# A change to a kernel

A Trainium2 kernel in raw Bass. Each change is traced through the code before it is run; then its result is given, and at the end why.

## The kernel

This version passes the check below. Parts that the changes do not touch are left out, as marked.

~~~python
from contextlib import ExitStack
import numpy as np
import concourse.bass as bass
from concourse import mybir
F32 = mybir.dt.float32
F16 = mybir.dt.float16
ALU = mybir.AluOpType
ACT = mybir.ActivationFunctionType
AX = mybir.AxisListType
P = 128
EPS = 1e-5
H = 16
# ... lines 13 to 17 left out
        self.engine, self.sem, self.n = engine, sem, 0
# ... lines 19 to 26 left out
def perceiver_kernel(nc, d, out):
    _, N_TOK, D = d["x"].shape
    _, M, C = d["ctx_768"].shape
# ... lines 30 to 33 left out
    NT = M // P
    CH = 7
    NCH = NT // CH
    assert NT % CH == 0
    CW = CH * C
    MAXC = 448
    MAXB = 2
    CLEN = CH * P
    assert CLEN == MAXB * MAXC
    CB = C - P
    NF, NF1 = F0 // P, F1 // P
    with ExitStack() as ctx:
# ... lines 46 to 54 left out
        spare = q_all[:, 3:5, :].rearrange("p a b -> p (a b)")
# ... lines 56 to 65 left out
        wv16 = sb("wv16", [P, 4, 1024], F16)
        v16 = sb("v16", [P, 2 * 8 * 130], F16)
        cp = wv16[:, 0:2, :].rearrange("p a n -> p (a n)").bitcast(F32).rearrange("p (k n) -> p k n", k=4)
        W = sb("W", [P, 15680], F32)
# ... lines 70 to 84 left out
        ps = ctx.enter_context(nc.psum_tensor("ps", [P, 8, 512], F32))
        ps_row = ps[:, :, :].rearrange("p b n -> p (b n)")
        col_in = att[:, 0:P]
        def dram(name, shape, dt=F16):
            return nc.dram_tensor(name, shape, dt, kind="Internal").ap()
        bk_scaled = small[:, 234:236]
        quarter, ones32 = small[:, 48:50], small[:, 64:96]
        ld_x, ld_bias, ld_w, ld_w2, st_out = (sem(n) for n in ("ld_x", "ld_bias", "ld_w", "ld_w2", "st_out"))
# ... lines 93 to 95 left out
        ld_cp = sem("ld_cp")
# ... lines 97 to 101 left out
        st_val, ld_val = ([sem(f"{name}{n}") for n in range(k)] for name, k in (("st_val", 2), ("ld_val", 3)))
        st_hi, st_low = ([sem(f"st_{part}{n}") for n in range(3)] for part in ("hi", "low"))
# ... lines 104 to 109 left out
        dve_own, pool_own = sem("dve_own"), sem("pool_own")
# ... lines 111 to 122 left out
        max_scored, max_reduced, max_copied, max_merged, maxima_made, shift_made, shift_turned, rows_made = (
            sem(n) for n in ("max_scored", "max_reduced", "max_copied", "max_merged", "maxima_made", "shift_made",
# ... lines 125 to 129 left out
        values0_summed, values0_out = sem("values0_summed"), sem("values0_out")
# ... lines 131 to 136 left out
        tail_blank, cp_blank = sem("tail_blank"), sem("cp_blank")
# ... lines 138 to 160 left out
        L0, L1 = XA(), XA()
        L0.n, L0.dh, L0.hp, L0.inner = 0, 16, 8, 256
        L0.wq, L0.wk, L0.wv = W[:, 0:512], W[:, 512:1024], W[:, 1024:1536]
        L0.wk16 = wv16[:, :, 256:512]
        L0.wv_low = wv16[:, 3, 0:256], wv16[:, 3, 512:768]
        L0.running = W[:, 5568:7360].bitcast(F16).rearrange("p (h k) -> p h k", h=H // 4)
        L0.k_parts = [W[:, 9152 + 448 * n:9152 + 448 * (n + 1)].bitcast(F16) for n in range(6)]
        L0.copied = [p16_flat[:, n * CLEN:(n + 1) * CLEN] for n in range(3)]
        L0.dram = dram("keys0_hi", (256, M)), dram("keys0_low", (256, M))
        L0.apart, L0.shift_rows = 4, (slice(32, 64), slice(96, 128))
        L1.n, L1.dh, L1.hp, L1.inner = 1, 64, 2, 1024
        L1.wq, L1.wk = stage[:, 0:2048], stage[:, 2048:4096]
        L1.wv, L1.wo = stage[:, 0:2048], stage[:, 2048:4096]
        L1.wv_low = wv16[:, 3, :], q_max[:, 0:1024]
# ... lines 175 to 179 left out
        L1.dram = dram("keys1_hi", (1024, M)), dram("keys1_low", (1024, M))
        L1.apart, L1.shift_rows = 1, slice(64, 96)
        L0.merge_after, L1.merge_after = 2, 1
# ... lines 183 to 187 left out
        L0.k0, L1.k0 = 0, L0.nB
        L0.ng, L1.ng = 1, 2
# ... lines 190 to 195 left out
        L0.gw, L1.gw = 256, 512
        L1.vw, L1.per_bank = 2 * L1.dh + 2, 3
        QUERIES = (1, 2)
        W1_OFF, W2_OFF, CA_OFF = 7616, 8640, 9664
# ... lines 200 to 290 left out
        def n_max(L, c, h):
            if L is L0:
                return c * L.hp + 2 * (h % L.apart) + h // L.apart + 1
            return NCH * L0.hp + L.place[c, h // L.hp] * L.hp + h % 2 + 1
        def k_part(L, b, part):
            return L.k_parts[2 * ((L.k0 + b) % 3) + part]
        def part_stores(L, c, g=0):
            last = L.k0 + L.place[c, (g + 1) * (L.nI // L.ng) - 1]
            return [16 * ((last - n) // 3 + 1) for n in range(3)]
        def turn_left(L, i, bank):
# ... lines 301 to 305 left out
            if kind == "keys":
                return [(keys_low, L.k0 + n + 1)]
            if kind == "values":
                return [(values0_out, 4 * n + h + 1)]
            if is_direct(L, h):
                left = [(max_reduced, N_RED[L.n, n, h])]
                return left + [(max_copied, N_COP[L.n, n, h - L.apart])] if L is L1 else left
            return [(max_copied, N_COP[L.n, n, h])]
        KW0_HOMES = stage[:, 0:3584], W[:, 1536:5120]
        KW0 = [r[:, 1792 * k:1792 * (k + 1)].bitcast(F16).rearrange("p (s k) -> p s k", s=4)
# ... lines 316 to 327 stand in the diff
        late_keys = [W[:, CLEN // 2 * n:CLEN // 2 * (n + 1)].bitcast(F16) for n in range(3)]
        late_parts = W[:, 5120:5120 + G0 * 2 * NCH].rearrange("p (h c) -> p h c", h=G0)
        LATE_BANKS = 4, 5, T0_BANK
        PASS_AT = 0, NT, NT + NT // 2, 2 * NT
        UNITS0 = PASS_AT[3]
        def pass_of(i):
# ... lines 334 to 337 left out
        def slots_of(a):
            return slice(0, 4) if a == 0 else slice(a - 1, 4, 2)
        def of_eight(region, a):
            return region if a == 0 else region.rearrange("p (k r) -> p k r", k=2)[:, :, 2 * (a - 1):2 * a]
        def heads0(region, a):
            return of_eight(region[:, G0 * min(a, 1):G0 * (min(a, 1) + 1)], a)
# ... lines 344 to 358 left out
        def late_upto(p, place):
            return min(-(-len(LATE) * (LATE_PLACES * p + place + 1) // (LATE_PLACES * (PASS_AT[2] // 2 - 3))), len(LATE))
        def bank0(i):
            return i % 2 * 2 if i < PASS_AT[2] else (4, 2, 0)[(i - PASS_AT[2]) % 3]
        def p_place(h):
            return h % 2 * 4 + h // 2
        def scored0(n):
            a, c = n // NCH, n % NCH
            return PASS_AT[a] + ((c + 1) * CH if a == 0 else -(-(c + 1) * CH // 2))
        def weighed0(n):
            return -(-scored0(n) // 2)
# ... lines 370 to 377 stand in the diff
        def s_bank(i):
            return ps[:, i % 3, :]
        def v_bank(i):
            return ps[:, 3 + i % 2, 0:L1.gw]
        def act_copies(i):
            return i % 2 == 1 or i < SECOND_SHIFT or i == NT
# ... lines 384 to 386 left out
        def n_scored1(g, t, j):
            return 2 * NT + (g * NT + t) * 2 + j + 1
        RAW1 = W[:, 14864:15254], W[:, 15254:15644], att[:, 512:772]
# ... lines 390 to 399 left out
        E0_VALUES = W[:, 11200:13248], W[:, 13248:15296]
        E0_KEYS = W[:, 0:2048], W[:, 2048:4096]
        E0_PROBS = W[:, 4096:6144], p16_flat.bitcast(F32)
        EXPERT0 = 2 * (E0_STAGE, E0_VALUES, E0_KEYS, E0_PROBS)
        F1W = 2 * F1
        def raw1(e, n):
            if e < 6:
                return (ctxT_a_hi, ctxT_a_lo, ctxT_b)[n][:, 2 * F1W * e:2 * F1W * (e + 1)].bitcast(F32)
            return W[:, F1W * (3 * (e - 6) + n):F1W * (3 * (e - 6) + n + 1)]
# ... lines 409 to 452 left out
        def sync(sp):
            def load_blocks(s, region, src):
                a, n = src.shape[0] // P, src.shape[1]
                sp.dma_start(by_rows(region, a, n), src.rearrange("(a p) n -> p a n", p=P)).then_inc(s, 16)
            def load_split(s, region, src):
                n = src.shape[1]
                sp.dma_start(region[:, 0:n], src[0:P, :]).then_inc(s, 16)
                sp.dma_start(region[0:CB, n:2 * n], src[P:C, :]).then_inc(s, 16)
# ... lines 461 to 466 left out
            def store_keys(L, b):
# ... lines 468 to 471 left out
                sp.dma_start(L.dram[0][rows, ks], k_part(L, b, 0)).then_inc(st_hi[n % 3], 16)
                sp.wait_ge(keys_low, n + 1)
                sp.dma_start(L.dram[1][rows, ks], k_part(L, b, 1)).then_inc(st_low[n % 3], 16)
            def wait_stores(L, c, g=0):
                for n, value in enumerate(part_stores(L, c, g)):
                    sp.wait_ge(st_hi[n], value)
                    sp.wait_ge(st_low[n], value)
            def load_keys0(n):
                g, c, own = min(n // NCH, 1), n % NCH, slots_of(n // NCH)
                wait_stores(L0, c)
                if n >= 4:
                    sp.wait_ge(scored, scored0(n - 4))
                for part, off in ((0, 0), (1, 16), (0, 48)):
                    src = L0.dram[part][g * P:(g + 1) * P, c * CLEN:(c + 1) * CLEN].rearrange(
                        "(s j p) k -> j p s k", j=2, p=16)
                    for j in range(2):
                        r = 64 * j + off
                        sp.dma_start(KW0[n % 4][r:r + 16, own, :], src[j][:, own, :]).then_inc(ld_group[n % 4], 16)
            def store_q0():
                sp.wait_ge(q_hi, 2)
                for dst, part in zip(q_dram, (q_part, q_rest)):
                    sp.dma_start(dst.rearrange("(g p) q -> p g q", p=P), part).then_inc(st_q, 16)
            def load_q0():
                sp.wait_ge(st_q, 32)
                for part, off in ((0, 0), (0, 16), (1, 48)):
                    src = q_dram[part].rearrange("(a j p) q -> j p a q", j=2, p=16)
                    for j in range(2):
                        r = 64 * j + off
                        sp.dma_start(q_one[r:r + 16, 0:1024].rearrange("p (a q) -> p a q", a=8),
                                     src[j]).then_inc(ld_q, 16)
            def load_late(m):
                c = m % NCH
                sp.wait_ge(st_hi[(2 * c + 1) % 3], 16 * ((2 * c + 1) // 3 + 1))
                if m >= 3:
                    sp.wait_ge(late_scored, LATE_PER_CHUNK * (m - 2))
                sp.dma_start(late_keys[m % 3], L0.dram[0][P:2 * P, c * CLEN:(c + 1) * CLEN]).then_inc(ld_late[m % 3], 16)
            def store_values(c):
                for u, own in enumerate((slice(0, 4 * VT0), slice(4 * VT0, VROW))):
# ... lines 510 to 521 stand in the diff
                if n >= 2:
                    sp.wait_ge(scored, n_scored1((n - 2) // NCH, ((n - 2) % NCH + 1) * CH - 1, 1))
                else:
                    sp.wait_ge(max_merged, len(N_MRG))
                both, hi = KW1[n % 2]
                ks, rows = slice(c * CLEN, (c + 1) * CLEN), slice(g * 512, (g + 1) * 512)
                hi_rows = hi[0:64, :, :]
                for dst, part in ((both[0:64, :, :], 0), (both[64:P, :, :], 1), (hi_rows, 0)):
                    src = L1.dram[part][rows, ks].rearrange("(h p) k -> p h k", p=64)
                    if n == 1 and dst is hi_rows:
                        sp.wait_ge(maxima_made, 5)
                    sp.dma_start(dst, src).then_inc(ld_keys[n % 2], 16)
# ... lines 534 to 536 left out
            load_blocks(ld_w, L0.wq, d["L0_xattn_Wq"])
# ... lines 538 to 546 left out
            load_split(ld_wv, L0.wv, d["L0_xattn_Wv"])
            load_chunk(2)
            load_chunk(3)
            for c in range(NCH):
                for i in range(L0.nI):
                    store_keys(L0, c * L0.nI + i)
                if c + 4 < NCH:
                    load_chunk(c + 4)
                if c == NCH - 1:
# ... lines 556 to 562 stand in the diff
                    store_q0()
                if c == 3:
                    load_q0()
                if c in (4, 5, 6):
                    load_values0(c - 4)
                if c in (7, 8, 9):
                    if c == 7:
                        sp.wait_ge(q_projected, 2)
                        sp.wait_ge(wv_made, 1)
                    load_late(c - 7)
            sp.wait_ge(tail_blank, 1)
            for name, lo, w in (("L0_xattn_b2", 0, D), ("L0_attn_c_attn_b", 2 * D, D), ("L0_attn_c_proj_b", 0, D),
                                ("L1_xattn_bo", 0, D), ("L0_ffn_bg", 0, NE)):
                sp.dma_start(bias_rows[BR[name]:BR[name] + 1, 0:w],
# ... lines 577 to 599 stand in the diff
            load_expert0(0)
            load_expert0(2)
            sp.wait_ge(weighed, NT)
            load_expert0(1)
            load_expert0(3)
            for e in range(4):
                sp.wait_ge(hid_summed, 2 * (e + 1))
                load_blocks(ld_exp0[e + 4], EXPERT0[e + 4][0], d["L0_ffn_W1"][e + 4])
                sp.wait_ge(w2_split, e + 1)
                load_blocks(ld_exp0[e + 4], EXPERT0[e + 4][1], d["L0_ffn_W2"][e + 4])
            sp.wait_ge(exp_summed, 5)
            load_blocks(ld_w, L1.wq, d["L1_xattn_Wq"])
# ... lines 612 to 614 left out
            load_split(ld_wv, L1.wv, d["L1_xattn_Wv"])
            load_blocks(ld_w2, L1.wo, d["L1_xattn_Wo"])
            def load_part1(e, n):
                name = ("L1_ffn_kernel_gating_EDF", "L1_ffn_kernel_up_EDF", "L1_ffn_kernel_down_EFD")[n]
                load_blocks(ld_exp1[e], raw1(e, n), d[name][e])
            for b in range(L1.nB):
                store_keys(L1, b)
                if 0 <= b - EARLY < 24:
# ... lines 623 to 625 left out
                    both, hi = KW1[0]
                    dst = (both[0:64, h, :], both[64:P, h, :], hi[0:64, h, :])[part]
                    sp.dma_start(dst, L1.dram[part % 2][h * 64:(h + 1) * 64, 0:CLEN]).then_inc(ld_keys[0], 16)
            load_keys1(1)
            wait_stores(L1, NCH - 1, 1)
            load_blocks(ld_bias, W[:, 14336:14848], d["L1_attn_W"])
            load_blocks(ld_bias, W[:, 14848:14864], d["L1_ffn_router_kernel_DE"])
            for n in range(2, 2 * NCH):
                load_keys1(n)
                for e, u in LOADS1.get(n - NCH, ()):
                    sp.wait_ge(values_summed, NT + chunks_used(e) * CH)
                    load_part1(e, u)
            sp.wait_ge(scored, n_scored1(1, (NCH - 1) * CH - 1, 1))
# ... lines 639 to 641 left out
            sp.wait_ge(values_summed, 2 * NT)
            for u in range(3):
                load_part1(5, u)
            sp.wait_ge(exp_added, 2 * NE)
            sp.dma_start(out[0], x[:, :]).then_inc(st_out, 16)
            sp.wait_ge(st_out, 16)
        def gpsimd(pool):
            settle = Settle(pool, pool_own)
            def rsqrt_var(k):
# ... lines 651 to 665 stand in the diff
            pool.memset(ident[:, :], 0.0)
            pool.memset(causal[:, :], 0.0)
            pool.memset(minus_half[:, :], -0.5)
            pool.memset(head16[:, :], 1.0)
            settle(pool.memset(lower[:, :, :], 1.0))
            pool.affine_select(out=ident[:, :], in_=ident[:, :], compare_op=ALU.not_equal, fill=1.0, base=0,
# ... lines 672 to 681 left out
            pool.memset(wv16[CB:P, 3, 0:256].bitcast(F32), 0.0)
            pool.memset(wv16[0:CB, 3, 512:768].bitcast(F32), 0.0).then_inc(rows_blank, 1)
            pool.wait_ge(rows_blank, 1)
            rsqrt_var(0)
            pool.wait_ge(ld_wk0, 32)
            split_weights16(L0.wk, L0.wk16, 256, L0.wk16[CB:P, 3, :]).then_inc(wk_made, 1)
            pool.wait_ge(wk_made, 1)
            pool.wait_ge(cols_made, 1)
            bk = CL["L0_xattn_bk"]
# ... lines 691 to 700 stand in the diff
                whole = ctx32[c % 3].rearrange("p (t c) -> p t c", t=CH)
                pool.wait_ge(ld_ctx[c % 3], 16 * (c // 3 + 1))
                pool.wait_ge(ctx_hi_cast, c + 1)
                pool.wait_ge(ctx_split, c)
                for t in range(CH):
                    ins = pool.tensor_tensor(ctx16[c % 4][:, t, C:2 * C], whole[:, t, :], ctx16[c % 4][:, t, 0:C],
                                             ALU.subtract)
# ... lines 708 to 718 left out
            pool.memset(q_two[CB:P, :].bitcast(F32), 0.0).then_inc(rows_blank, 1)
# ... lines 720 to 725 left out
            pool.memset(KW1[0][1][CB:P, :, :].rearrange("p h k -> p (h k)").bitcast(F32), VS16).then_inc(keys_const, 1)
            pool.wait_ge(keys_const, 2)
            pool.wait_ge(q_hi, 4)
            hi, both = (t.rearrange("p (i j q) -> p i j q", i=8, j=2) for t in (q_max, q_one))
            for j in range(2):
                rows = slice(64 * j, 64 * (j + 1))
                settle(pool.tensor_copy(both[0:CB, :, j, :], hi[rows, :, j, :]))
# ... lines 733 to 747 left out
            pool.tensor_copy(q_max[CB:P, 0:1024], wv16[0:CB, 3, :]).then_inc(low_placed, 1)
            pool.wait_ge(low_placed, 1)
            pool.wait_ge(maxima_made, 5)
            pool.memset(KW1[1][1][CB:P, :, :].rearrange("p h k -> p (h k)").bitcast(F32), VS16).then_inc(keys_const, 1)
            pool.wait_ge(keys_const, 3)
            for e in range(SPLIT):
                pool.wait_ge(ld_exp1[e], 48)
                for n in range(3):
# ... lines 756 to 758 left out
                    pool.tensor_tensor(low, raw, hi, ALU.subtract).then_inc(w1_split, 1)
# ... lines 760 to 762 left out
        def tensor(pe):
# ... lines 764 to 772 left out
            def project_q(L):
                wq = by_rows(L.wq, 2, L.inner)
                pe.wait_ge(ld_w, PROJ_IN[L.n])
                pe.wait_ge(ln_made, 1 if L is L0 else 4)
# ... lines 777 to 782 left out
            def turn_ab(c, bank, hi_left):
                c16 = ctx16[c % 4]
                hi, b = (ps[:, bank + n, :].bitcast(F16) for n in range(2))
# ... lines 786 to 797 left out
            def turn_lo(c, bank):
                lo = ps[:, bank, :].bitcast(F16)
                for t in range(CH):
                    ins = pe.transpose(lo[:, t * P:(t + 1) * P], ctx16[c % 4][:, t, C:C + P], ident16[:, :])
                ins.then_inc(lo_turned, 1)
            def project_keys(L, b, bank):
                c, i = L.blocks[b]
                ws = slice(i * P, (i + 1) * P)
                pe.wait_ge(wk_made, L.n + 1)
                if L is L0 and i == 0:
# ... lines 808 to 811 left out
                for n, (k0, k1) in enumerate(banks):
                    ks = slice(c * CLEN + k0, c * CLEN + k1)
# ... lines 814 to 818 left out
                for n, (k0, k1) in enumerate(banks):
                    rows = slice(n * CB, (n + 1) * CB)
# ... lines 821 to 823 left out
            def value_products(o, k, wv_low, vs):
                ks = slice(k * P, (k + 1) * P)
                mm(o, ctxT_a_hi[:, ks], wv16[:, 0, vs], True, False)
                mm(o, ctxT_a_hi[:, ks], wv16[:, 1, vs], False, False)
                mm(o, ctxT_a_lo[:, ks], wv16[:, 0, vs], False, False)
                mm(o, ctxT_b[:, ks], wv16[:, 2, vs], False, False)
                return mm(o, ctxT_b[:, ks], wv_low[half_of(k % CH)][:, vs], False, True)
# ... lines 831 to 840 stand in the diff
                pe.wait_ge(keys_hi, 2 * c + 1)
                for r in range(4):
                    rows, h = slice(32 * r, 32 * (r + 1)), 2 * r + e
                    ins = mm(ps[:, banks[r // 2] + r % 2, 0:MAXC], q_max[rows, h * P:(h + 1) * P],
                             k_part(L0, 2 * c, 0)[rows, n * MAXC:(n + 1) * MAXC], True, True)
                    if r % 2:
                        ins.then_inc(max_scored, 1)
            def score_pair(L, c, h, banks):
                b = L.place[c, h // L.hp]
                pe.wait_ge(keys_hi, L.k0 + b + 1)
                for n in range(MAXB):
                    for j in range(2):
                        rows, hj = slice(64 * j, 64 * (j + 1)), h + j * L.apart
# ... lines 854 to 861 left out
            def first_pass(L):
                for i, (kind, n, h) in enumerate(TURNS[L.n]):
# ... lines 864 to 884 left out
                    elif is_direct(L, h):
                        if n == 0:
                            pe.wait_ge(q_hi, 1 if L is L0 else 4)
# ... lines 888 to 895 left out
                if L is L0:
# ... lines 897 to 899 left out
                    pe.wait_ge(values0_out, 4 * NCH)
                    turn_shift0(O0_BANK)
            def score0(i):
# ... lines 903 to 905 left out
                elif i >= 2:
# ... lines 907 to 910 left out
                for k, t in enumerate(tiles_of(i)):
                    n = a * NCH + t // CH
                    if t % CH == 0:
                        pe.wait_ge(ld_group[n % 4], 96 * (n // 4 + 1))
                    own = slice(t % CH * P, (t % CH + 1) * P)
                    for m, s in enumerate(slots):
                        for j in range(2):
                            rows, place, heads = slice(64 * j, 64 * (j + 1)), 2 * k + m, 4 * min(a, 1) + s
                            ins = mm(ps[:, bank + j, place * P:(place + 1) * P], KW0[n % 4][rows, s, own],
                                     q_one[rows, heads * P:(heads + 1) * P], True, True)
                ins.then_inc(scored, 1)
            def weigh_all(i):
                n, t = i // CH, i
                pe.wait_ge(exped, i + 1)
                if t % CH == 0:
                    pe.wait_ge(ld_val[n % 3], 16 * (n // 3 + 1))
# ... lines 927 to 933 stand in the diff
                return ins
            def weigh_half(a, i):
                pe.wait_ge(exped, i + 1)
                for k, t in enumerate(tiles_of(i)):
                    n = a * NCH + t // CH
# ... lines 939 to 946 stand in the diff
                return ins
            def score_late(j):
                if j >= 3:
                    pe.wait_ge(*late_left(j - 3))
                if j == TURN_LATE:
# ... lines 952 to 958 left out
                rows = slice(64 * (h // 4), 64 * (h // 4 + 1))
                mm(ps[:, LATE_BANKS[j % 3], 0:MAXC], q_max[rows, (G0 + h) * P:(G0 + h + 1) * P],
                   late_keys[m % 3][rows, half * MAXC:(half + 1) * MAXC], True, True).then_inc(late_scored, 1)
            def attend0():
# ... lines 963 to 966 left out
                for p in range(UNITS0 // 2 + 1):
                    for place in range(2):
                        while done < late_upto(p, place):
                            score_late(done)
                            done += 1
                        if place == 0 and p == 0:
                            run_on(0, 5)
                        elif place == 0 and p == PASS_AT[2] // 2 - 1:
# ... lines 975 to 988 left out
            def score1(g, t, j):
# ... lines 990 to 997 left out
                both, hi = KW1[n % 2]
# ... lines 999 to 1024 left out
            def attend1():
# ... lines 1026 to 1029 left out
                for i in range(2 * NT + 1):
                    g, t = i // NT, i % NT
                    if i < 2 * NT:
# ... lines 1033 to 1038 left out
                        value_products(v_bank(i), t, L1.wv_low, slice(g * L1.gw, (g + 1) * L1.gw)).then_inc(values_summed, 1)
# ... lines 1040 to 1065 left out
            pe.wait_ge(ld_w2, REST_IN[0])
# ... lines 1067 to 1110 left out
            def quarter(r):
# ... lines 1112 to 1115 left out
                for i in range(4):
                    v0 = 16 * sa_head(r, i)
# ... lines 1118 to 1128 left out
            pe.wait_ge(ld_cp, 64)
# ... lines 1130 to 1185 left out
            pe.wait_ge(ld_w2, REST_IN[1])
# ... lines 1187 to 1252 left out
            def down1(p):
# ... lines 1254 to 1258 left out
                for f in range(NF1):
                    if e < SPLIT:
                        hi, low = (t[:, f, :] for t in fuse_parts[b])
# ... lines 1262 to 1273 left out
        def scalar(act):
            def exp(out_, in_, scale=1.0):
                return act.activation(out_, in_, ACT.Exp, scale=scale)
            def copy_xnT(k, bank):
                act.wait_ge(ln_turned, k + 1)
                act.copy(xnT[:, :, :], ps[:, bank, 0:2 * P].rearrange("p (a b) -> p a b", a=2)).then_inc(ln_made, 1)
            def cast_chunk(c):
# ... lines 1281 to 1283 left out
                act.copy(ctx16[c % 4][:, :, 0:C],
                         ctx32[c % 3].rearrange("p (t c) -> p t c", t=CH)).then_inc(ctx_hi_cast, 1)
            def keys_out(L, b, bank):
                n = L.k0 + b
                src, dst = ps_row[:, 512 * bank:512 * bank + CLEN], k_part(L, b, 0)
                act.wait_ge(keys_summed, n + 1)
                if b >= 3:
                    c, i = L.blocks[b - 3]
                    if L is L1 or i == 0:
                        act.wait_ge(max_scored, n_max(L, c, (i + 1) * L.hp - 1))
                    act.wait_ge(st_hi[n % 3], 16 * ((n - 3) // 3 + 1))
                if L is L0:
                    i = b % L.nI
                    ins = act.activation(dst, src, ACT.Identity, bias=bk_scaled[:, i:i + 1])
                else:
                    ins = act.copy(dst, src)
                ins.then_inc(keys_hi, 1)
            def copy_maxima(L, c, h, bank):
                banks = 2 if L is L0 else 3
                src = ps[:, bank:bank + banks, 0:MAXC]
                act.wait_ge(max_scored, n_max(L, c, h if L is L0 else h + 1))
                if m := N_MRG.get((L.n, c, h)):
                    if m > 3:
                        act.wait_ge(max_merged, m - 3)
                    dst = L.copied[m % 3]
                else:
                    dst = L.running[:, among(L, h), :]
# ... lines 1311 to 1322 stand in the diff
                        act.wait_ge(hi_turned, n + 1)
                        act.copy(ctxT_a_hi[:, n * CLEN:(n + 1) * CLEN],
                                 ps[:, BANK0[i], :].bitcast(F16)[:, 0:CLEN]).then_inc(hi_out, 1)
                    elif kind == "lo":
                        if n + 2 < NCH:
                            cast_chunk(n + 2)
                    elif kind == "keys":
                        if L is L0 and n == 0:
                            act.wait_ge(cols_turned, 1)
                            act.copy(cols[:, :], ps[:, 3, 0:P]).then_inc(cols_made, 1)
                            act.wait_ge(bk_made, 1)
                        keys_out(L, n, BANK[L.n][i])
                    elif kind == "values":
                        values0_copy(n, h, BANK[L.n][i])
                    elif kind == "max" and not is_direct(L, h):
                        if L is L1 and i == len(TURNS[1]) - 2:
# ... lines 1339 to 1352 left out
            def attend1():
# ... lines 1354 to 1357 left out
                for g in range(2):
                    for t in range(NT):
                        i = g * NT + t
                        if act_copies(i):
                            act.wait_ge(values_summed, i + 1)
                            if i >= 2:
                                act.wait_ge(weighed, NT + i - 1)
                            act.copy(v_tile(i)[:, :, 0:L1.dh],
                                     v_bank(i).rearrange("p (h c) -> p h c", h=8)).then_inc(values_hi_act, 1)
                        for j in range(2):
                            bank = s_bank(2 * i + j)
                            act.wait_ge(scored, n_scored1(g, t, j))
                            if i >= 2:
                                act.wait_ge(weighed, NT + i - 1)
                            exp(p_split(0, t % 2, j), bank, 1.0 / VS)
                            exp(bank, bank, 1.0 / VS).then_inc(exped, 1)
                        if i == NT:
                            act.wait_ge(weighed, 2 * NT)
                            act.copy(sums_of(1, RAW1[1]), sums_of(1, ps[:, O1_BANK + 1, :])).then_inc(sums_copied, 1)
# ... lines 1377 to 1393 left out
            act.copy(v_tok[:, 0:D], ps[:, 2, 0:D]).then_inc(step_act, 1)
            for r in range(4):
# ... lines 1396 to 1398 left out
                if r:
                    act.wait_ge(sa_turned, r)
                    act.copy(sa_probT[:, 4 * (r - 1):4 * r, :].rearrange("p n q -> p (n q)"), ps[:, r - 1, :]).then_inc(sa_copied, 1)
            act.wait_ge(sa_turned, 4)
            act.copy(sa_probT[:, 12:16, :].rearrange("p n q -> p (n q)"), ps[:, 3, :]).then_inc(sa_copied, 1)
# ... lines 1404 to 1423 left out
            for e in range(NE):
                gelu0(e)
                if e == 0:
                    act.wait_ge(step_pe, PE_WT)
                    act.copy(wT, ps[0:8, 0, 0:P]).then_inc(step_act, 1)
# ... lines 1429 to 1435 left out
            act.activation(L1.wk16[CB:P, 2, :], wk_b, ACT.Copy, scale=VS).then_inc(wk_scaled, 1)
# ... lines 1437 to 1445 left out
            for n, (a, b, bank) in enumerate(((0, 4, 3), (4, 7, 0), (7, 8, 1))):
                act.wait_ge(wo_turned, n + 1)
                act.copy(attT1[:, a:b, :], ps[:, bank, 0:(b - a) * P].rearrange("p (a q) -> p a q", q=P)).then_inc(wo_in, 1)
            act.wait_ge(step_pe, PE_WROWS)
            act.copy(w_rows, ps[:, 7, 0:D]).then_inc(step_act, 1)
# ... lines 1451 to 1454 left out
            act.copy(kept_maskT[:, P:2 * P], ps[:, 2, 0:P]).then_inc(step_act, 1)
            act.wait_ge(step_pe, PE_KEPT)
            act.copy(kept_maskT[:, 0:P], ps[:, 5, 0:P]).then_inc(step_act, 1)
# ... lines 1458 to 1466 left out
        def vector(dve):
# ... lines 1468 to 1474 left out
            def layernorm(k):
# ... lines 1476 to 1480 left out
                ts(xn[:, :], x[:, :], mv[:, 0:1], rstd, ALU.subtract, ALU.mult).then_inc(ln_xn, 1)
# ... lines 1482 to 1485 left out
            def split_chunk(c):
# ... lines 1487 to 1489 left out
                tt(ctx16[c % 4][:, :, C:2 * C], whole, ctx16[c % 4][:, :, 0:C], ALU.subtract).then_inc(ctx_split, 1)
            def keys_low_out(L, b, bank):
                n = L.k0 + b
                src = ps_row[:, 512 * bank:512 * bank + CLEN]
                hi, low = (k_part(L, b, part) for part in range(2))
# ... lines 1495 to 1511 left out
            def first_pass(L):
# ... lines 1513 to 1550 left out
                if L is L0:
# ... lines 1552 to 1560 left out
                    dve.tensor_reduce(mx_all[:, 0:4].rearrange("p (r e) -> p e r", r=2), heads[:, :, :, 0:w], AX.X,
                                      ALU.max).then_inc(maxima_made, 1)
                    dve.wait_ge(maxima_made, 1)
                    shift0(0)
                    place_shift0(0, O0_BANK)
            def shift0(a):
                mx, hi16 = heads0(mx_all, a), heads0(shift_hi, a)
                hi, low = (of_eight(shift_pair[:, G0 * n:G0 * (n + 1)], a) for n in range(2))
# ... lines 1569 to 1571 left out
                tt(low, mx, hi16, ALU.subtract).then_inc(shift_made, 1)
# ... lines 1573 to 1582 left out
            def late_maxima():
                parts = late_parts.rearrange("p (k r) c -> p k r c", k=2)
                def late_shift(a):
                    dve.tensor_reduce(heads0(mx_all, a), parts[:, :, 2 * (a - 1):2 * a, :], AX.X,
                                      ALU.max).then_inc(maxima_made, 1)
                    dve.wait_ge(maxima_made, a + 1)
# ... lines 1589 to 1604 left out
            def maxima1(g):
# ... lines 1606 to 1620 left out
                dve.tensor_reduce(mx.rearrange("p (u j) -> p u j", j=2), heads[:, :, :, 0:w], AX.X,
                                  ALU.max).then_inc(maxima_made, 1)
                dve.wait_ge(maxima_made, 4 + g)
# ... lines 1624 to 1630 left out
                tt(shift_pair[:, H + 8 * g:H + 8 * (g + 1)], mx, hi16, ALU.subtract).then_inc(shift_made, 1)
# ... lines 1632 to 1650 left out
            def split_values1(i):
# ... lines 1652 to 1655 left out
                else:
                    dve.wait_ge(values_summed, i + 1)
                    dve.wait_ge(weighed, NT + i - 1)
                    dve.tensor_copy(v4[:, :, 0:L1.dh], vp).then_inc(values_hi, 1)
                    dve.wait_ge(values_hi, n_copies(i))
                tt(v4[:, :, L1.dh + 2:L1.vw], vp, v4[:, :, 0:L1.dh], ALU.subtract).then_inc(values_made, 1)
            def normalise0():
                dve.wait_ge(weighed, NT)
# ... lines 1664 to 1671 left out
                dst = att[:, D // 2:D].rearrange("p (b a e c) -> p a b e c", b=2, a=2, e=2)
# ... lines 1673 to 1677 left out
            def normalise1():
                dh, vw, gw, per = L1.dh, L1.vw, L1.gw, L1.per_bank
                inv = small[:, 224:232]
                dve.wait_ge(weighed, 3 * NT)
                for b in range(3):
# ... lines 1683 to 1691 left out
                    tt(a, a, bc(i, 2, [P, nh, dh]), ALU.mult).then_inc(att_parts, 1)
            def read_sums1(b):
                dve.wait_ge(weighed, 2 * NT)
                dve.tensor_copy(sums_of(b, RAW1[b]), sums_of(b, ps[:, O1_BANK + b, :])).then_inc(sums_read, 1)
            def divide1():
                dh, vw, per = L1.dh, L1.vw, L1.per_bank
# ... lines 1698 to 1700 left out
                for b in range(3):
# ... lines 1702 to 1704 left out
                    tt(att[:, h0 * dh:(h0 + nh) * dh].rearrange("p (h c) -> p h c", h=nh), o[:, :, dh + 2:vw],
                       o[:, :, 0:dh], ALU.add).then_inc(sums_added, 1)
# ... lines 1707 to 1710 left out
                tt(a, a, bc(inv, 2, [P, 8, L1.dh]), ALU.mult).then_inc(att_made, 1)
                dve.wait_ge(att_made, 2)
            def attend0():
                first_pass(L0)
                dve.wait_ge(values0_out, 4 * NCH)
                dve.memset(cp, 0.0).then_inc(cp_blank, 1)
# ... lines 1717 to 1721 left out
            def attend1():
                first_pass(L1)
                second_maxima, first_sums = maxima1(1), divide1()
                for g in range(2):
                    for t in range(NT):
# ... lines 1727 to 1730 left out
                        for j in range(2):
                            dve.wait_ge(exped, n_scored1(g, t, j))
                            tt(p_split(1, t % 2, j), s_bank(2 * i + j), p_split(0, t % 2, j),
                               ALU.subtract).then_inc(low_made, 1)
# ... lines 1735 to 1740 left out
            def gate(k, bank, second):
# ... lines 1742 to 1747 left out
                ts(g_pr, logits, mxe, None, ALU.subtract).then_inc(gate_pr, 1)
# ... lines 1749 to 1759 left out
                if second:
                    settle(dve.tensor_reduce(mxe, g_pr, AX.X, ALU.max))
                    ts(g_pr, g_pr, mxe, None, ALU.subtract).then_inc(gate_pr, 1)
# ... lines 1763 to 1808 left out
            for r in range(4):
# ... lines 1810 to 1812 left out
                tt(sa_prob[:, 4 * r:4 * (r + 1), :], scores, bc(own, 2, [P, 4, P]), ALU.subtract).then_inc(sa_centred, 1)
# ... lines 1814 to 1819 left out
            def split_w2(e):
                hi, low = w2_parts[e % 2]
                dve.wait_ge(w2_cast, e + 1)
                dve.scalar_tensor_tensor(out=low, in0=by_rows(EXPERT0[e][1], NF, D), scalar=WS, in1=hi, op0=ALU.mult,
                                         op1=ALU.subtract).then_inc(w2_split, 1)
            def split_hidden(e, k):
                own = slice(4 * k, 4 * (k + 1))
                hi, low = (t[:, own, :] for t in h_parts[e % 2])
# ... lines 1828 to 1831 left out
                tt(low, hT2[e % 2][:, own, :], hi, ALU.subtract).then_inc(h_split, 1)
# ... lines 1833 to 1858 left out
            hi, low = (t.rearrange("p (b i j q) -> p b i j q", b=2, i=4, j=2) for t in (q_max, q_two))
            q4 = ps[:, 6:8, :].rearrange("p b (i q) -> p b i q", i=4)
            for j in range(2):
                rows = slice(64 * j, 64 * (j + 1))
                dve.scalar_tensor_tensor(out=low[0:CB, :, :, j, :], in0=q4[rows], scalar=0.125, in1=hi[rows, :, :, j, :],
                                         op0=ALU.mult, op1=ALU.subtract).then_inc(q_low, 1)
# ... lines 1865 to 1882 left out
            tt(prob, prob, mask, ALU.subtract).then_inc(step_dve, 1)
# ... lines 1884 to 1896 left out
            tt(xT_parts[1], xnT[:, :, :], xT_parts[0], ALU.subtract).then_inc(x_split, 1)
            for p in range(NE):
# ... lines 1899 to 1904 left out
                if e < SPLIT:
                    hi, low = fuse_parts[b]
                    settle(dve.scalar_tensor_tensor(out=flat, in0=up, scalar=1.0 / WS, in1=sg, op0=ALU.mult, op1=ALU.mult))
                    settle(dve.tensor_copy(hi, fuse[b]))
                    tt(low, fuse[b], hi, ALU.subtract).then_inc(hid_made, 1)
# ... lines 1910 to 1937 left out
~~~

## The check

Each version is built for the chip and then run in the instruction-level simulator with its race detector on. The run must end, and the outputs must be finite and agree with the reference within bounds. A version can fail by a data race, a semaphore race, a deadlock, NaN or inf, wrong values, a read of memory that it has not written, or a refusal by the build. The simulator fills memory that was never written with NaN and refuses most reads of bytes that still belong to an earlier tile.

## Change 1, to the kernel above

~~~diff
--- before.py
+++ after.py
@@ -316,12 +316,12 @@
                for r in KW0_HOMES for k in range(2)]
         p_whole = [r[:, 1024 * k:1024 * (k + 1)] for r in (p16_flat.bitcast(F32), W[:, 5568:7616]) for k in range(2)]
         VW0, G0 = L0.dh + 1, H // 2
-        VT0 = G0 * VW0
+        VT0 = 4 * VW0
         VROW = CH * VT0 + 16
         VPARTS = ((0, 2), (2, 4), (4, 5), (5, CH))
-        v_out = spare[:, 0:4 * VROW].bitcast(F32).rearrange("p (g n) -> p g n", g=2)
-        v_in = [W[:, 11840 + n * VROW:11840 + (n + 1) * VROW] for n in range(3)]
-        values_dram = dram("values0", (NCH, P, 2, VROW), F32)
+        v_out = spare[:, 0:8 * VROW].bitcast(F32).rearrange("p (f n) -> p f n", f=4)
+        v_in = [W[:, 11840 + n * 2 * VROW:11840 + (n + 1) * 2 * VROW] for n in range(3)]
+        values_dram = dram("values0", (NCH, P, 4, VROW), F32)
         O0_BANK, T0_BANK = 6, 7
         PAIRS0 = NT // 2
         assert NT % 2 == 0
@@ -370,8 +370,9 @@
         def loads0():
             late = [(5 * (m - 2), "late", m) for m in range(3, LATE_CHUNKS)]
             values = [(2 * weighed0(n - 3) + 1, "values", n) for n in range(3, 3 * NCH)]
-            keys = [(scored0(n - 4), "keys", n) for n in range(4, 3 * NCH)]
-            return sorted(late + values + keys)
+            keys = [(scored0(n - 4) if n >= 4 else n, "keys", n) for n in range(2, 3 * NCH)]
+            weights = [(NT + 2 + 8 * n, "weights", n) for n in range(4)]
+            return sorted(late + values + keys + weights)
         KW1 = [[W[:, o:o + 3584].bitcast(F16).rearrange("p (h k) -> p h k", h=8) for o in (7168 * n, 7168 * n + 3584)]
                for n in range(2)]
         O1_BANK = 5
@@ -510,12 +511,16 @@
                     sp.wait_ge(values0_out, 4 * c + 2 * u + 2)
                     sp.dma_start(values_dram[c, :, :, own], v_out[:, :, own]).then_inc(st_val[u], 16)
             def load_values0(n):
-                g, c = min(n // NCH, 1), n % NCH
+                a, c = n // NCH, n % NCH
                 for u in range(2):
                     sp.wait_ge(st_val[u], 16 * (c + 1))
                 if n >= 3:
                     sp.wait_ge(weighed, weighed0(n - 3))
-                sp.dma_start(v_in[n % 3], values_dram[c, :, g, :]).then_inc(ld_val[n % 3], 16)
+                if a:
+                    sp.dma_start(v_in[n % 3][:, 0:VROW], values_dram[c, :, a + 1, :]).then_inc(ld_val[n % 3], 16)
+                else:
+                    sp.dma_start(v_in[n % 3].rearrange("p (f n) -> p f n", f=2),
+                                 values_dram[c, :, 0:2, :]).then_inc(ld_val[n % 3], 16)
             def load_keys1(n):
                 g, c = n // NCH, n % NCH
                 wait_stores(L1, c, g)
@@ -556,7 +561,7 @@
                     sp.wait_ge(ctx_split, NCH)
                     sp.wait_ge(lo_turned, NCH)
                     sp.wait_ge(keys_const, 1)
-                    for n in range(4):
+                    for n in range(2):
                         load_keys0(n)
                 store_values(c)
                 if c == 2:
@@ -577,23 +582,30 @@
                              d[name].rearrange("(a n) -> a n", a=1)[:, lo:lo + w]).then_inc(ld_bias, 16)
             load_blocks(ld_bias, tail[:, 256:272], d["L0_ffn_Wg"])
             sp.dma_start(bias2, d["L0_ffn_b2"]).then_inc(ld_bias, 16)
-            sp.wait_ge(maxima_made, 1)
-            wait_stores(L0, NCH - 1)
-            load_blocks(ld_w2, W[:, W1_OFF:], d["L0_xattn_W1"])
-            load_blocks(ld_w2, W[:, W2_OFF:], d["L0_xattn_W2"])
-            load_blocks(ld_w2, W[:, CA_OFF:], d["L0_attn_c_attn_w"])
-            sp.wait_ge(cp_blank, 1)
-            proj = d["L0_attn_c_proj_w"].rearrange("(a k b d) n -> a b d k n", a=2, k=4, b=2)
-            for i in range(4):
-                sp.dma_start(cp[32 * i:32 * i + 16, :, :], proj[i // 2, i % 2]).then_inc(ld_cp, 16)
+            def load_next(n):
+                if n == 0:
+                    load_blocks(ld_w2, W[:, W1_OFF:], d["L0_xattn_W1"])
+                elif n == 1:
+                    load_blocks(ld_w2, W[:, W2_OFF:], d["L0_xattn_W2"])
+                elif n == 2:
+                    load_blocks(ld_w2, W[:, CA_OFF:], d["L0_attn_c_attn_w"])
+                else:
+                    sp.wait_ge(cp_blank, 1)
+                    proj = d["L0_attn_c_proj_w"].rearrange("(a k b d) n -> a b d k n", a=2, k=4, b=2)
+                    for i in range(4):
+                        sp.dma_start(cp[32 * i:32 * i + 16, :, :], proj[i // 2, i % 2]).then_inc(ld_cp, 16)
             def load_expert0(e):
                 load_blocks(ld_exp0[e], EXPERT0[e][0], d["L0_ffn_W1"][e])
                 load_blocks(ld_exp0[e], EXPERT0[e][1], d["L0_ffn_W2"][e])
+            sp.wait_ge(maxima_made, 1)
+            wait_stores(L0, NCH - 1)
             for _, kind, n in loads0():
                 if kind == "late":
                     load_late(n)
                 elif kind == "values":
                     load_values0(n)
+                elif kind == "weights":
+                    load_next(n)
                 else:
                     load_keys0(n)
             sp.wait_ge(scored, 2 * NT)
@@ -651,15 +663,22 @@
                 rstd = small[:, 8:9]
                 pool.wait_ge(ln_var, k + 1)
                 pool.tensor_tensor(rstd, rstd, minus_half[:, :], ALU.pow).then_inc(ln_rstd, 1)
-            def split_weights16(w, dst, n, low=None):
+            def split_weights16(w, dst, n, low=None, fours=False):
                 top, rest = w[:, 0:n], w[0:CB, n:2 * n]
+                hi, hi_low, rest_hi, rest_low, rest_two = dst[:, 0, :], dst[:, 1, :], dst[0:CB, 2, :], dst[0:CB, 3, :], dst[CB:P, 2, :]
                 settle(pool.tensor_scalar(top, top, VS, None, ALU.mult))
-                settle(pool.tensor_copy(dst[:, 0, :], top))
-                settle(pool.tensor_tensor(dst[:, 1, :], top, dst[:, 0, :], ALU.subtract))
                 settle(pool.tensor_scalar(rest, rest, VS, None, ALU.mult))
-                settle(pool.tensor_copy(dst[0:CB, 2, :], rest))
-                settle(pool.tensor_tensor(dst[0:CB, 3, :], rest, dst[0:CB, 2, :], ALU.subtract))
-                ins = pool.tensor_copy(dst[CB:P, 2, :], rest)
+                parts = [(top, rest, hi, hi_low, rest_hi, rest_low, rest_two)]
+                if fours:
+                    parts = [[t[:, g * P:(g + 1) * P].rearrange("p (b a n) -> p a b n", a=2, b=2) for t in parts[0][0:2]]
+                             + [t[:, g * P:(g + 1) * P].rearrange("p (a b n) -> p a b n", a=2, b=2) for t in parts[0][2:]]
+                             for g in range(2)]
+                for top, rest, hi, hi_low, rest_hi, rest_low, rest_two in parts:
+                    settle(pool.tensor_copy(hi, top))
+                    settle(pool.tensor_tensor(hi_low, top, hi, ALU.subtract))
+                    settle(pool.tensor_copy(rest_hi, rest))
+                    settle(pool.tensor_tensor(rest_low, rest, rest_hi, ALU.subtract))
+                    ins = pool.tensor_copy(rest_two, rest)
                 if low is not None:
                     ins = pool.tensor_copy(low, dst[0:CB, 3, :])
                 return ins
@@ -691,10 +710,10 @@
             pool.tensor_scalar(bk_scaled, cols[:, bk:bk + 2], VS, None, ALU.mult).then_inc(bk_made, 1)
             pool.wait_ge(bk_made, 1)
             pool.wait_ge(ld_wv, WV_IN[0])
-            settle(split_weights16(L0.wv, wv16[:, :, 0:256], 256, L0.wv_low[1][CB:P, :]))
+            settle(split_weights16(L0.wv, wv16[:, :, 0:256], 256, L0.wv_low[1][CB:P, :], True))
             settle(pool.memset(v_out[:, :, :], 0.0))
-            for g in range(2):
-                ins = pool.memset(v_out[:, g, 0:CH * VT0].rearrange("p (h c) -> p h c", c=VW0)[:, :, L0.dh:VW0], 1.0)
+            for f in range(4):
+                ins = pool.memset(v_out[:, f, 0:CH * VT0].rearrange("p (h c) -> p h c", c=VW0)[:, :, L0.dh:VW0], 1.0)
             ins.then_inc(wv_made, 1)
             pool.wait_ge(wv_made, 1)
             for c in range(POOL_SPLITS, NCH):
@@ -831,10 +850,10 @@
             def values0(c, u, bank):
                 pe.wait_ge(wv_made, 1)
                 a, b = VPARTS[u]
-                halves = ps[:, bank, :].rearrange("p (g n) -> p g n", g=2)
+                fours = ps[:, bank, :].rearrange("p (f n) -> p f n", f=4)
                 for t in range(a, b):
                     k = c * CH + t
-                    ins = value_products(halves[:, :, (t - a) * P:(t - a + 1) * P], k, L0.wv_low, slice(0, L0.gw))
+                    ins = value_products(fours[:, :, (t - a) * 64:(t - a + 1) * 64], k, L0.wv_low, slice(0, L0.gw))
                 ins.then_inc(values0_summed, 1)
             def score_four(c, u, banks):
                 n, e = u // 2, u % 2
@@ -927,7 +946,8 @@
                 for k in range(2):
                     for r in range(4):
                         h = 4 * k + r
-                        v0, place = t % CH * VT0 + h * VW0, p_place(h)
+                        v0 = h // 2 % 2 * VROW + t % CH * VT0 + (h // 4 * 2 + h % 2) * VW0
+                        place = p_place(h)
                         ins = mm(ps[32 * r:32 * (r + 1), O0_BANK, k * P:(k + 1) * P], v_in[n % 3][:, v0:v0 + 32],
                                  p_whole[i % 4][:, place * P:(place + 1) * P], i == 0 and k == 0, t == NT - 1,
                                  skip_group_check=True)
@@ -939,8 +959,7 @@
                     if t % CH == 0:
                         pe.wait_ge(ld_val[n % 3], 16 * (n // 3 + 1))
                     for r in range(4):
-                        h = 4 * (r // 2) + 2 * (a - 1) + r % 2
-                        v0, place = t % CH * VT0 + h * VW0, r % 2 * 4 + 2 * k + r // 2
+                        v0, place = t % CH * VT0 + r * VW0, r % 2 * 4 + 2 * k + r // 2
                         ins = mm(ps[32 * r:32 * (r + 1), O0_BANK, (a + 1) * P:(a + 2) * P], v_in[n % 3][:, v0:v0 + 32],
                                  p_whole[i % 4][:, place * P:(place + 1) * P], False, t == NT - 1,
                                  skip_group_check=True)
@@ -1311,12 +1330,12 @@
                 act.copy(dst.rearrange("p (n k) -> p n k", n=banks), src).then_inc(max_copied, 1)
             def values0_copy(c, u, bank):
                 a, b = VPARTS[u]
-                src = ps[:, bank, :].rearrange("p (g h c) -> p g h c", g=2, c=L0.dh)
-                dst = v_out[:, :, a * VT0:b * VT0].rearrange("p g (h c) -> p g h c", c=VW0)
+                src = ps[:, bank, :].rearrange("p (f h c) -> p f h c", f=4, c=L0.dh)
+                dst = v_out[:, :, a * VT0:b * VT0].rearrange("p f (h c) -> p f h c", c=VW0)
                 act.wait_ge(values0_summed, 4 * c + u + 1)
                 if c:
                     act.wait_ge(st_val[u // 2], 16 * c)
-                act.copy(dst[:, :, :, 0:L0.dh], src[:, :, 0:(b - a) * G0, :]).then_inc(values0_out, 1)
+                act.copy(dst[:, :, :, 0:L0.dh], src[:, :, 0:(b - a) * 4, :]).then_inc(values0_out, 1)
             def first_pass(L):
                 for i, (kind, n, h) in enumerate(TURNS[L.n]):
                     if kind == "ab":
~~~

### Trace

1. Hunks in order.
- H1: `VT0` goes from 136 to 68. `v_out` becomes [P,4,VROW] in `spare`. `v_in` slots become 2·VROW wide from W column 11840. `values_dram` gets 4 rows.
- H2: `loads0` gains keys 2 and 3 and four "weights" entries at NT+2+8n.
- H3: `load_values0` loads row a+1, or rows 0:2 when a=0, on `ld_val`.
- H4: the early `load_keys0` calls cover n=0,1 only.
- H5: the W1, W2, CA and `cp` loads move into `load_next` (`ld_w2`, `ld_cp`, `cp_blank`).
- H6, H7: `split_weights16` permutes the wv columns, and the ones are set in four rows.
- H8: the `values0` PSUM output is 4×64.
- H9, H10: new `v0` in `weigh_all` and `weigh_half`.
- H11: `values0_copy` works on four rows.

2. Sizes. VW0=17, so the new VROW = 7·68+16 = 492; the old was 7·136+16 = 968. `v_out` needs 8·492 = 3936 fp16 elements of `spare`, against 3872 before. The shape of `q_all` is left out. The `rearrange` with a=8 and the slice `q_one[..., 0:1024]` do not give its row width, so the fit cannot be formed from the printed lines.
`v_in` spans 11840 to 11840+3·984 = 14792, against 14744 before. W has 15680 columns, and `RAW1` begins at 14864. `k_parts` end at 9152+6·448 = 11840, directly below the first slot. Among printed names only `E0_VALUES` (11200:15296) and `W[:, 14336:14848]` cover 14744:14792. `load_expert0(1)` follows `sp.wait_ge(weighed, NT)`, which is after the last read of `v_in`, and the other comes later on the same queue.

3. Column permutation. In half g the source is split as "(b a n)" with n=32 and the destination as "(a b n)". The source block of 32 columns at index 2b+a holds heads 8g+4b+2a+{0,1} and lands at destination block 2a+b. Destination 64-column group f=2g+a therefore holds heads 8g+2a+{0,1} and then 8g+4+2a+{0,1}. Group 0 has heads 0,1,4,5; group 1 has 2,3,6,7; group 2 has 8,9,12,13; group 3 has 10,11,14,15.
All five destination planes use the same view. `low` is copied from `dst[0:CB, 3, :]`, which is already permuted and settled by `settle(pool.tensor_tensor(rest_low, ...))`. The views have three free dims, all stepping inside the row.

4. Pool neighbours. Are both scalings finished before the copies? Both `tensor_scalar` calls are settled first. `ins = pool.tensor_copy(rest_two, rest)` for g=0 is not settled itself. It writes `dst[CB:P, 2, 0:128]` and reads `rest`; the next instruction reads `top` and writes plane 0 columns 128:256, so the bytes are disjoint. `wv_made` is raised after `settle(split_weights16(...))`, and PE waits on `wv_made`. For wk, `fours=False` yields a single part with the old operations, reordered only in the scaling.

5. `values0` and its copy. `fours` is [P,4,128]. Tile t−a takes 64 columns per row, and b−a ≤ 2 gives at most 128. The output has 4·64 = 256 columns in one bank, matching `slice(0, 256)`. The second tile's start clears the written-bits of the bank, but the first tile's five matmuls precede it in PE order, and the Trainium skill page "PSUM — Partial Sum Buffer" states that this clears bits and not data.
In the copy, `src` is [P,4,8,16] sliced to (b−a)·4, and `dst` has (b−a)·68/17 = (b−a)·4 heads, so the shapes agree. Tile t, slot s lands at t·68+s·17. `store_values` splits at 4·VT0 = 272: parts u=0,1 write 0:272, parts 2,3 write 272:476, and the pad 476:492 comes from the zero memset. The ones view has 476/17 = 28 heads per row.

6. `weigh_all`. For h=0,1, `v0` is row 0, slots 0,1. For h=2,3 it is row 1, slots 0,1. For h=4,5 it is row 0, slots 2,3, and for h=6,7 row 1, slots 2,3. This equals the layout of step 3. The furthest read starts at 492+6·68+51 = 951 and ends at 983, inside the 984 columns, all loaded by the a=0 DMA.

7. `weigh_half`. For a=1 the old heads were h=0,1,4,5 of g=1, which are 8,9,12,13, now group 2 = a+1. For a=2 they were 2,3,6,7, now group 3. Slot r matches the order of r. The furthest read is 408+51+32 = 491 ≤ 492, so only freshly loaded columns are read. Each `load_values0` still issues one DMA of 16, so `16 * (n // 3 + 1)` holds. Slot reuse is guarded by `sp.wait_ge(weighed, weighed0(n - 3))`, and the DRAM read by both `st_val` waits.

8. Moved keys 2 and 3. `KW0[2]` and `KW0[3]` lie in W[:, 1536:5120]. They are now issued after `maxima_made`≥1 and `wait_stores(L0, NCH - 1)`, later on SP than before, and the `keys_const`, `ctx_split` and `lo_turned` waits still precede them. Each issues 6 DMAs, 96 in all, which `pe.wait_ge(ld_group[n % 4], 96 * (n // 4 + 1))` expects.
Can SP block ahead of them? Their sort keys are 2 and 3. The late entries have 5, 10, …; values start at 2·4+1 = 9 (scored0(0)=7, weighed0(0)=4); keys 4 has 7. Keys 2 and 3 therefore go first. `maxima_made`=1 comes from the DVE reduce in `first_pass(L0)`, before the shifts that scoring needs, so it does not depend on chunks 2 and 3. No cycle arises. Ties in the sort compare strings and then integers.

9. Moved weights. The old guards `maxima_made` and `wait_stores` still stand ahead of the loop. W1 at 7616 and W2 at 8640 are 1024 columns apart, and CA starts at 9664. `p_whole` uses W 5568:7616 and `late_parts` start at 5120, both below. The CA width is left out; its region is unchanged, and `v_in` starts where it did.
`cp_blank` is raised after `dve.wait_ge(values0_out, 4 * NCH)`, following `first_pass(L0)`, long before key NT+26. Is the loop still draining? The three `load_blocks` add no wait, and the remaining entries keep their relative order.
The consumers wait `pe.wait_ge(ld_w2, REST_IN[0])` and `pe.wait_ge(ld_cp, 64)`. The number of increments is the same: three on `ld_w2` and four on `ld_cp`. The next printed `ld_w2` load follows `sp.wait_ge(exp_summed, 5)`. `load_expert0` comes after the loop, so it is still issued after the weights.

10. Weighing. The layout agrees end to end from wv to both weigh functions, the semaphore counts are unchanged, and the moved loads only go later behind the same guards. The riskiest new access is the 984-column load into `v_in[n % 3]`, closed against PE reads by `sp.wait_ge(weighed, weighed0(n - 3))` and toward PE by the `ld_val` wait. What remains open is the 64-element growth in `spare` and the 48-column growth in W, whose neighbours are partly left out. The printed lines show no fault, so a pass is forecast.

Verdict before the run: it passes the check (chance of passing: 82 in 100).

### Result

The version failed with a data race.

~~~text
RaceCondition: Serialization hazard (Pool instruction with Q7 core 0 writing SBUF partitions 64-79 then Pool instruction with Q7 core 4 writing SBUF partitions 64-79): the earlier instruction is Pool instruction #34 and engine Pool is only synchronized with Pool instructions through #33 when the current instruction issues; two Q7 cores both reading, or both writing, the same 16 SBUF partitions at the same time can corrupt data and hang the Pool engine (seen on trn2 hardware). Make the Pool engine wait for the earlier instruction's completion before it issues the current one.
Earlier instruction:
I-1987 :  PL TensorCopy wait:S[pool_own]>=14 out=[dt.float16@wv16_set+264192:[[4096, 64], [1, 128]]] in=[dt.float32@W_set+1280:[[15680, 64], [32, 2], [64, 2], [1, 32]]] 
Current instruction:
I-1988 :  PL TensorCopy out=[dt.float16@wv16_set+128:[[4096, 128], [1, 128]]] in=[dt.float32@W_set+1152:[[15680, 128], [32, 2], [64, 2], [1, 32]]]  update:S[pool_own]++1
~~~

## Trying a fix

The message names the earlier TensorCopy I-1987, output 64 partitions of `wv16`, and the current one I-1988, output 128 partitions from W column 1152. They are `pool.tensor_copy(rest_two, rest)` for g=0 and `settle(pool.tensor_copy(hi, top))` for g=1. Q7 cores count from the operand's start partition: core 0 of the first writes 64-79, core 4 of the second writes 64-79. Pool is synchronized only through #33. The change's loop over `parts` put a full-height copy behind the unsettled one; disjoint columns, step 4's argument, do not help. A repair must wait for `rest_two` between groups. Settling it at the loop's head does so and leaves the returned instruction unsettled for callers that add `then_inc`. The final `low` copy also starts at CB, so its cores match.

~~~diff
--- before.py
+++ after.py
@@ -674,5 +674,8 @@
                              + [t[:, g * P:(g + 1) * P].rearrange("p (a b n) -> p a b n", a=2, b=2) for t in parts[0][2:]]
                              for g in range(2)]
+                ins = None
                 for top, rest, hi, hi_low, rest_hi, rest_low, rest_two in parts:
+                    if ins is not None:
+                        settle(ins)
                     settle(pool.tensor_copy(hi, top))
                     settle(pool.tensor_tensor(hi_low, top, hi, ALU.subtract))
~~~

The g=0 `rest_two` copy now finishes before g=1 starts, so no two cores write partitions 64-79 together. With one part nothing is added, and `settle` likely counts its own increments on `pool_own`, so one more stays consistent. The run stopped early on Pool, so later faults may still be hidden: the 48 extra columns of W up to 14792 border left-out names, and the moved loads have not yet been exercised. The printed layout and counts agree, which favours a pass. Chance of passing: 77 in 100.

The patched version passed the check.

The pass confirms the wait between the two trips as the missing one; the simulator ran it, no chip did. The patch cures the fault: `rest_two` of g=0 completes before the next `hi` copy, and the permutation and moved loads stay. It gives up only the overlap of those two copies. How `settle` counts rests on left-out lines, as the forecast's "likely" says. The wider regions and moved loads, which the forecast left open, pass too.

## Why change 1 failed

Two Q7 cores must not both write, or both read, the same 16 partitions at once, whichever columns they touch: the message gives the rule by partitions alone, and the two outputs that it prints share no bytes. The Trainium skill page "GPSIMD Engine Reference" says consecutive Pool instructions are no barrier between cores. Before the change, no full-height copy followed the unsettled `rest_two` inside the function, and `wk_made` or the outer `settle` waited after each printed call. The message reports corruption and hangs seen on trn2.

The trace in hindsight. Step 4 isolated the exact pair and closed it wrongly: "the next instruction reads `top` and writes plane 0 columns 128:256, so the bytes are disjoint." The bytes are disjoint, but the step took byte overlap for the only hazard between two Pool instructions and did not ask which core writes which partitions.

The printed code showed the difference. The output `dst[CB:P, 2, :]` of the `rest_two` copy starts at partition 64, so its cores are counted from there, and the new loop follows it with a 128-partition copy whose output starts at partition 0. Printed shifted copies elsewhere are guarded, as in `settle(pool.tensor_copy(both[0:CB, :, j, :], hi[rows, :, j, :]))` and `pool.wait_ge(low_placed, 1)`.

Step 10's "The printed lines show no fault" falls with step 4. The layout of steps 3, 6 and 7 holds, and the patched version passes with it unchanged.

To carry over. When a change adds, loops or reorders GpSimd compute instructions, compare the start partitions of their operands, outputs with outputs and inputs with inputs, also where an instruction does not shift its data. Where two different cores would write, or would read, the same 16 partitions in two instructions, check that a completion wait stands between them. Disjoint columns do not close that question.
